# A change to a kernel

A Trainium2 kernel in Tile for eight cores. Each change is traced through the code before it is run; then its result is given, and at the end why.

## The inputs

From the reference program:

~~~python
kernel_name = 'mk_sandwich_d1_jaxref_r8_c62636'
~~~

The reference program's inputs, by name, type and shape, before any split over the cores:

~~~text
L0_attn_x: bfloat16 [16, 512, 128]
L0_attn_W_q: bfloat16 [128, 128]
L0_attn_b_q: bfloat16 [128]
L0_attn_W_k: bfloat16 [128, 128]
L0_attn_b_k: bfloat16 [128]
L0_attn_W_v: bfloat16 [128, 128]
L0_attn_b_v: bfloat16 [128]
L0_attn_W_o: bfloat16 [128, 128]
L0_attn_b_o: bfloat16 [128]
L0_attn_rel_k_table: bfloat16 [5, 8]
L0_attn_rel_v_table: bfloat16 [5, 8]
L0_ffn_router_w: bfloat16 [8, 128]
L0_ffn_router_bias: bfloat16 [8]
L0_ffn_sw1: bfloat16 [128, 256]
L0_ffn_sw3: bfloat16 [128, 256]
L0_ffn_sw2: bfloat16 [256, 128]
L0_ffn_ew1: bfloat16 [8, 128, 128]
L0_ffn_ew2: bfloat16 [8, 128, 128]
~~~

## The kernel

This version passes the check below.

~~~python
import concourse.bass as bass
from concourse import mybir
FP32 = mybir.dt.float32
BF = mybir.dt.bfloat16
AF = mybir.ActivationFunctionType
ALU = mybir.AluOpType
AX = mybir.AxisListType
H = 16
NE = 8
SCALE = 8.0 ** -0.5
EPS = 1e-5
LIMIT = 70.0
def input_shard_spec():
    return {"L0_attn_x": (("core_a", "core_b", "hbm"), None, None)}
def kernel(tc, ins, outs):
    nc = tc.nc
    out = outs[0]
    g = {k.replace("L0_attn_", "").replace("L0_ffn_", ""): v for k, v in ins.items()}
    from contextlib import ExitStack
    with ExitStack() as st:
        cpool = st.enter_context(tc.sbuf_pool(name="const", bufs=1))
        wk = st.enter_context(tc.sbuf_pool(name="work", bufs=3))
        ppool = st.enter_context(tc.sbuf_pool(name="probs", bufs=12))
        big = st.enter_context(tc.psum_pool(name="big", bufs=4))
        accp = st.enter_context(tc.psum_pool(name="accp", bufs=1))
        misc = st.enter_context(tc.psum_pool(name="misc", bufs=1))
        dpool = st.enter_context(tc.tile_pool(name="dram", bufs=1, space=bass.MemoryType.DRAM))
        def C(shape, dt, name):
            return cpool.tile(shape, dt, name=name)
        xt = C([128, 2, 516], BF, "xt")
        xall = C([128, 8, 1032], BF, "xall")
        xv = g["x"][:, :, :].rearrange("b (t p) d -> p b t d", p=128)
        w = {n: C([128, 128], BF, n) for n in ("W_q", "W_k", "W_v", "W_o")}
        rowb = C([3, 128], BF, "rowb")
        rowr = C([NE, 128], BF, "rowr")
        tabs = C([10, 8], BF, "tabs")
        bv_rep = C([128, 128], BF, "bv_rep")
        rv0_rep = C([128, 8], BF, "rv0_rep")
        def load_x(lo, n):
            t = lo % 4
            nc.sync.dma_start(out=xt[:, lo // 4, 128 * t:128 * (t + n)].rearrange("p (t d) -> p t d", d=128),
                              in_=xv[:, lo // 4, t:t + n, :])
        def xtile(b, t):
            return xt[:, b, 128 * t:128 * t + 128]
        load_x(0, 2)
        nc.scalar.dma_start(out=tabs[0:5, :], in_=g["rel_k_table"][:, :])
        nc.sync.dma_start(out=rowb[1:2, :], in_=g["b_k"][:].unsqueeze(0))
        nc.scalar.dma_start(out=w["W_k"][:], in_=g["W_k"][:, :])
        nc.sync.dma_start(out=rowb[0:1, :], in_=g["b_q"][:].unsqueeze(0))
        nc.scalar.dma_start(out=tabs[5:10, :], in_=g["rel_v_table"][:, :])
        nc.sync.dma_start(out=rowb[2:3, :], in_=g["b_v"][:].unsqueeze(0))
        nc.scalar.dma_start(out=w["W_q"][:], in_=g["W_q"][:, :])
        load_x(2, 2)
        nc.scalar.dma_start(out=w["W_v"][:], in_=g["W_v"][:, :])
        nc.sync.dma_start(out=bv_rep[:], in_=g["b_v"][:].partition_broadcast(128))
        nc.scalar.dma_start(out=rv0_rep[:], in_=g["rel_v_table"][0, :].partition_broadcast(128))
        load_x(4, 4)
        nc.sync.dma_start(out=rowr[:], in_=g["router_w"][:, :])
        ident = C([128, 128], BF, "ident")
        nc.gpsimd.memset(ident[:], 0.0)
        nc.gpsimd.affine_select(out=ident[:], in_=ident[:], pattern=[[-1, 128]], compare_op=ALU.not_equal,
                                fill=1.0, base=0, channel_multiplier=1)
        neghalf = C([128, 8], FP32, "neghalf")
        nc.gpsimd.memset(neghalf[:], -0.5)
        hm = C([128, H], FP32, "hm")
        nc.gpsimd.memset(hm[:], 1.0)
        nc.gpsimd.affine_select(out=hm[:], in_=hm[:], pattern=[[-8, H]], compare_op=ALU.is_ge,
                                fill=0.0, base=0, channel_multiplier=1)
        nc.gpsimd.affine_select(out=hm[:], in_=hm[:], pattern=[[8, H]], compare_op=ALU.is_ge,
                                fill=0.0, base=7, channel_multiplier=-1)
        vaug = C([128, 8, H, 9], BF, "vaug")
        dmy = C([128, 1], FP32, "dmy")
        tabx = C([10, H, 8], BF, "tabx")
        cols = C([128, 32], FP32, "cols")
        kb3 = C([128, 3], FP32, "kb3")
        def bias_columns():
            ps_c = misc.tile([128, 32], FP32, name="ps_c", tag="p0")
            nc.tensor.matmul(ps_c[:, 16:26], lhsT=tabx[:].rearrange("p h d -> p (h d)"),
                             rhs=ident[0:10, 0:10], start=True, stop=True)
            nc.tensor.matmul(ps_c[:, 8:11], lhsT=rowb[:], rhs=ident[0:3, 0:3], start=True, stop=True)
            nc.vector.tensor_copy(out=cols[:, 16:26], in_=ps_c[:, 16:26])
            nc.vector.tensor_copy(out=cols[:, 8:11], in_=ps_c[:, 8:11])
            nc.vector.tensor_scalar(out=kb3[:], in0=cols[:, 16:19], scalar1=cols[:, 9:10], scalar2=None, op0=ALU.add)
        def router_columns():
            ps_r = misc.tile([128, NE], FP32, name="ps_r", tag="p0")
            nc.tensor.matmul(ps_r[:], lhsT=rowr[:], rhs=ident[0:NE, 0:NE], start=True, stop=True)
            nc.vector.tensor_copy(out=cols[:, 0:8], in_=ps_r[:])
        rwT, vb3, kd = cols[:, 0:8], C([128, 3], FP32, "vb3"), C([128, 3], FP32, "kd")
        vb = C([128, H, 8], FP32, "vb")
        def late_constants():
            nc.gpsimd.memset(vaug[:, :, :, 8:9], 1.0)
            nc.gpsimd.tensor_tensor(out=vb[:], in0=bv_rep[:].rearrange("p (h d) -> p h d", d=8),
                                    in1=rv0_rep[:].unsqueeze(1).to_broadcast([128, H, 8]), op=ALU.add)
        sw1 = C([128, 256], BF, "sw1")
        sw3 = C([128, 256], BF, "sw3")
        sw2 = C([128, 2, 128], BF, "sw2")
        ew1 = C([128, NE, 128], BF, "ew1")
        ew2 = C([128, NE, 128], BF, "ew2")
        xt2 = C([128, 3, 2, 128], BF, "xt2")
        bo_rep = C([128, 128], BF, "bo_rep")
        rb_rep = C([128, NE], BF, "rb_rep")
        bones = C([128, H, 8], BF, "bones")
        pnum = C([128, H, 9], BF, "pnum")
        pden = C([128, H, 9], BF, "pden")
        identf = C([128, 128], FP32, "identf")
        sel = C([128, NE, 128], BF, "sel")
        ones = C([128, 128], BF, "ones")
        combs = C([128, 5, 2, 128], BF, "combs")
        comb = [combs[:, i, :, :] for i in range(5)]
        bos = C([128, 128], BF, "bos")
        sw2h = C([128, 2, 128], BF, "sw2h")
        rb2 = C([128, NE], FP32, "rb2")
        def early_constants():
            nc.gpsimd.memset(ones[:], 1.0)
            nc.gpsimd.tensor_copy(out=identf[:], in_=ident[:])
            nc.gpsimd.tensor_copy(out=bones[:], in_=hm[:].unsqueeze(2).to_broadcast([128, H, 8]))
            nc.gpsimd.memset(pnum[:], 0.0)
            nc.gpsimd.affine_select(out=pnum[:, :, 0:8], in_=pnum[:, :, 0:8], pattern=[[-8, H], [-1, 8]],
                                    compare_op=ALU.not_equal, fill=1.0, base=0, channel_multiplier=1)
            nc.gpsimd.memset(pden[:], 0.0)
            nc.gpsimd.tensor_scalar(out=pden[:, :, 8], in0=hm[:], scalar1=0.125, scalar2=0.0, op0=ALU.mult, op1=ALU.add)
        def sel_constant():
            for e in range(NE):
                nc.gpsimd.tensor_copy(out=sel[:, e, :], in_=ident[:, e:e + 1].to_broadcast([128, 128]))
        def later_constants():
            nc.sync.dma_start(out=w["W_o"][:], in_=g["W_o"][:, :])
            nc.sync.dma_start(out=bo_rep[:], in_=g["b_o"][:].partition_broadcast(128))
            xp = g["x"][:, :, :].rearrange("b (u p i) d -> b u p i d", u=2, p=128, i=2)
            for j in range(3):
                nc.sync.dma_start(out=xt2[:, j, :, :], in_=xp[j // 2, j % 2])
            nc.sync.dma_start(out=rb_rep[:], in_=g["router_bias"][:].partition_broadcast(128))
            nc.sync.dma_start(out=sw1[:], in_=g["sw1"][:, :])
            nc.sync.dma_start(out=sw3[:], in_=g["sw3"][:, :])
            nc.sync.dma_start(out=sw2[:], in_=g["sw2"][:, :].rearrange("(c p) d -> p c d", p=128))
            nc.sync.dma_start(out=ew1[:], in_=g["ew1"][:, :, :].rearrange("e p h -> p e h"))
            nc.sync.dma_start(out=ew2[:], in_=g["ew2"][:, :, :].rearrange("e p h -> p e h"))
        def rel_columns():
            nc.vector.tensor_scalar(out=vb3[:], in0=cols[:, 21:24], scalar1=cols[:, 10:11], scalar2=None, op0=ALU.add)
            nc.vector.tensor_scalar(out=kd[:], in0=cols[:, 16:19], scalar1=cols[:, 16:17], scalar2=None,
                                    op0=ALU.subtract)
        def last_constants():
            nc.gpsimd.tensor_scalar(out=bos[:], in0=bo_rep[:], scalar1=1.0 / 128, scalar2=0.0, op0=ALU.mult, op1=ALU.add)
            nc.gpsimd.tensor_scalar(out=rb2[:], in0=rb_rep[:], scalar1=2.0, scalar2=0.0, op0=ALU.mult, op1=ALU.add)
            nc.gpsimd.tensor_scalar(out=sw2h[:], in0=sw2[:], scalar1=0.5, scalar2=0.0, op0=ALU.mult, op1=ALU.add)
        def rstd_of(mv, n, name):
            r = wk.tile([128, n], FP32, name=name + "_r")
            nc.vector.tensor_scalar(out=mv[:, :, 1], in0=mv[:, :, 1], scalar1=EPS, scalar2=None, op0=ALU.add)
            nc.gpsimd.tensor_tensor(out=r[:], in0=mv[:, :, 1], in1=neghalf[:, 0:n], op=ALU.pow)
            return r
        def ln_stats(srcs, name):
            n = len(srcs)
            stt = wk.tile([128, n, 6], FP32, name=name + "_st")
            mv = wk.tile([128, n, 2], FP32, name=name + "_mv")
            for i, s in enumerate(srcs):
                nc.vector.bn_stats(out=stt[:, i, :], in_=s)
            for i in range(n):
                nc.vector.bn_aggr(out=mv[:, i, :], in_=stt[:, i, :])
            return mv, rstd_of(mv, n, name)
        xnT = C([128, 2, 512], BF, "xnT")
        QT = C([128, 2, 512], BF, "QT")
        K0 = C([128, 2, 512], BF, "K0")
        kpad = [C([128, H, 512], BF, f"kpad{b}") for b in range(2)]
        numT = C([128, 2, 512], BF, "numT")
        denT = C([128, 2, 512], BF, "denT")
        def head(b, t0, nt):
            n, lo = 128 * nt, 128 * t0
            mv, r = ln_stats([xtile(b, t0 + i) for i in range(nt)], "ln1")
            yield
            xn = wk.tile([128, nt, 128], BF, name="xn")
            for i in range(nt):
                nc.vector.tensor_scalar(out=xn[:, i, :], in0=xtile(b, t0 + i), scalar1=mv[:, i, 0:1],
                                        scalar2=r[:, i:i + 1], op0=ALU.subtract, op1=ALU.mult)
            if b == 0 and t0 == 0:
                nc.vector.tensor_copy(out=tabx[:], in_=tabs[:].unsqueeze(1).to_broadcast([10, H, 8]))
            pt = misc.tile([128, nt, 128], BF, name="pt", tag="m")
            for i in range(nt):
                nc.tensor.transpose(pt[:, i, :], xn[:, i, :], ident[:])
            nc.vector.tensor_copy(out=xnT[:, b, lo:lo + n], in_=pt[:].rearrange("p a c -> p (a c)"))
            yield
            pk = misc.tile([128, n], FP32, name="pk", tag="p0")
            nc.tensor.matmul(pk[:], lhsT=w["W_k"][:], rhs=xnT[:, b, lo:lo + n], start=True, stop=True)
            pq = misc.tile([128, n], FP32, name="pq", tag="p1")
            nc.tensor.matmul(pq[:], lhsT=w["W_q"][:], rhs=xnT[:, b, lo:lo + n], start=True, stop=True)
            if t0 == 0 and b == 0:
                nc.scalar.activation(out=K0[:, b, lo:lo + n], in_=pk[:], func=AF.Identity, bias=kb3[:, 0:1])
            else:
                nc.vector.tensor_scalar(out=K0[:, b, lo:lo + n], in0=pk[:], scalar1=kb3[:, 0:1],
                                        scalar2=None, op0=ALU.add)
            nc.vector.tensor_scalar(out=QT[:, b, lo:lo + n], in0=pq[:], scalar1=cols[:, 8:9],
                                    scalar2=None, op0=ALU.add)
            yield
            pv = misc.tile([128, n], FP32, name="pv", tag="m")
            for i in range(nt):
                nc.tensor.matmul(pv[:, 128 * i:128 * i + 128], lhsT=xnT[:, b, lo + 128 * i:lo + 128 * i + 128],
                                 rhs=w["W_v"][:], start=True, stop=True)
            def values():
                nc.vector.tensor_tensor(out=vaug[:, 4 * b + t0:4 * b + t0 + nt, :, 0:8],
                                        in0=pv[:].rearrange("p (t h d) -> p t h d", t=nt, d=8),
                                        in1=vb[:].unsqueeze(1).to_broadcast([128, nt, H, 8]), op=ALU.add)
            if b == 1:
                values()
            for h in range(H):
                if b == 0:
                    nc.vector.tensor_scalar(out=kpad[b][:, h, lo:lo + n], in0=K0[:, b, lo:lo + n],
                                            scalar1=hm[:, h:h + 1], scalar2=None, op0=ALU.mult)
                else:
                    nc.sync.dma_start(out=kpad[b][8 * h:8 * h + 8, h, lo:lo + n],
                                      in_=K0[8 * h:8 * h + 8, b, lo:lo + n])
                if h == 7 and b == 0:
                    values()
                    yield
        def diag(b, lo, n):
            l1 = max(lo, 1)
            z = l1 - lo
            T = wk.tile([128, 2, n], BF, name="T")
            if z:
                nc.gpsimd.memset(T[:, 1, 0:1], 0.0)
            e = nc.vector
            e.scalar_tensor_tensor(out=T[:, 0, :], in0=K0[:, b, lo:lo + n], scalar=kd[:, 2:3],
                                   in1=QT[:, b, lo:lo + n], op0=ALU.add, op1=ALU.mult)
            e.scalar_tensor_tensor(out=T[:, 1, z:n], in0=K0[:, b, l1 - 1:lo + n - 1], scalar=kd[:, 1:2],
                                   in1=QT[:, b, l1:lo + n], op0=ALU.add, op1=ALU.mult)
            pc = misc.tile([128, 2, n], FP32, name="pc", tag="m")
            for j in range(2):
                nc.tensor.matmul(pc[:, j, :], lhsT=bones[:].rearrange("p h d -> p (h d)"), rhs=T[:, j, :],
                                 start=True, stop=True)
            yield
            E = wk.tile([128, 2, n], BF, name="E")
            nc.scalar.activation(out=E[:], in_=pc[:], func=AF.Exp, scale=SCALE)
            if z:
                nc.gpsimd.memset(E[:, 1, 0:1], 0.0)
            pv = misc.tile([128, 2, n], FP32, name="pvd", tag="m")
            nc.tensor.matmul(pv[:, 0, :], lhsT=w["W_v"][:], rhs=xnT[:, b, lo:lo + n], start=True, stop=True)
            nc.tensor.matmul(pv[:, 1, z:n], lhsT=w["W_v"][:], rhs=xnT[:, b, l1 - 1:lo + n - 1], start=True, stop=True)
            t1 = wk.tile([128, n], BF, name="t1")
            if z:
                nc.gpsimd.memset(t1[:, 0:1], 0.0)
            nc.vector.scalar_tensor_tensor(out=t1[:, z:n], in0=pv[:, 1, z:n], scalar=vb3[:, 1:2], in1=E[:, 1, z:n],
                                           op0=ALU.add, op1=ALU.mult)
            nu = numT[:, b, lo:lo + n]
            nc.vector.scalar_tensor_tensor(out=nu, in0=pv[:, 0, :], scalar=vb3[:, 2:3], in1=E[:, 0, :],
                                           op0=ALU.add, op1=ALU.mult)
            nc.vector.tensor_tensor(out=nu, in0=nu, in1=t1[:], op=ALU.add)
            nc.vector.tensor_tensor(out=denT[:, b, lo:lo + n], in0=E[:, 0, :], in1=E[:, 1, :], op=ALU.add)
        units = [(0, 0, 2), (0, 256, 2), (1, 0, 2), (1, 256, 1), (1, 384, 1)]
        def attn_steps(q0, nt):
            t0 = q0 // 128
            steps = []
            for gp in range(2):
                h8 = range(8 * gp, 8 * gp + 8)
                if nt == 1:
                    steps += [[(h, kb, q0, 128) for h in h8] for kb in range(t0, -1, -1)]
                    continue
                wide = [[(4 * hg + i, kb, q0, 256) for i in range(4)] for hg in (2 * gp, 2 * gp + 1)
                        for kb in range(t0 + 1)]
                tri = [[(h, t0 + 1, q0 + 128, 128) for h in h8]]
                steps += wide + tri
            if nt == 1:
                steps = [s for kb in range(t0 + 1) for s in (steps[kb], steps[t0 + 1 + kb])]
            return [s[i * len(s) // 2:(i + 1) * len(s) // 2] for s in steps for i in range(2)]
        def scores(b, step):
            wd = step[0][3]
            S = big.tile([128, 512], FP32, name="S", tag="S")
            rel = step[0][2] - 128 * step[0][1]
            per = 512 // wd
            for i, (h, kb, q0, _) in enumerate(step):
                nc.tensor.matmul(S[:, i * wd:(i + 1) * wd], lhsT=kpad[b][:, h, 128 * kb:128 * kb + 128],
                                 rhs=QT[:, b, q0:q0 + wd], start=True, stop=True, skip_group_check=True)
            P = ppool.tile([128, 512], BF, name="P")
            ex = nc.scalar.activation(out=P[:], in_=S[:], func=AF.Exp, scale=SCALE)
            if rel <= 128:
                cut = min(wd, 129) if rel == 0 else 1
                Pb = P[:].rearrange("p (n w) -> p n w", w=wd)[:, :, 0:cut]
                nc.gpsimd.affine_select(out=Pb, in_=Pb, pattern=[[0, per], [1, cut]], compare_op=ALU.is_ge, fill=0.0,
                                        base=rel - 2, channel_multiplier=-1)
            return P, ex
        def weigh(b, u0, step, P, acc, first):
            wd = step[0][3]
            for i, (h, kb, q0, _) in enumerate(step):
                for o in range(0, wd, 128):
                    nc.tensor.matmul(acc[:, (q0 + o - u0) // 128, h, :], lhsT=P[:, i * wd + o:i * wd + o + 128],
                                     rhs=vaug[:, 4 * b + kb, h, :], start=first, stop=False, skip_group_check=True)
                    first = False
        def finish_acc(b, q0, nt, acc):
            for qt in range(nt):
                q = q0 + 128 * qt
                nc.tensor.matmul(acc[:, qt, :, :], lhsT=numT[:, b, q:q + 128], rhs=pnum[:], start=False,
                                 stop=False, skip_group_check=True)
                nc.tensor.matmul(acc[:, qt, :, :], lhsT=denT[:, b, q:q + 128], rhs=pden[:], start=False,
                                 stop=(qt == nt - 1), skip_group_check=True)
            rc = wk.tile([128, nt, H], FP32, name="rc")
            nc.vector.reciprocal(out=rc[:], in_=acc[:, :, :, 8])
            O = wk.tile([128, nt, H, 8], BF, name="O")
            nc.vector.tensor_tensor(out=O[:], in0=acc[:, :, :, 0:8],
                                    in1=rc[:].unsqueeze(3).to_broadcast([128, nt, H, 8]), op=ALU.mult)
            return O
        def transposed(src, nt, tag, dt=BF, idt=None):
            pt = misc.tile([128, nt, 128], dt, name="pt2", tag=tag)
            for i in range(nt):
                nc.tensor.transpose(pt[:, i, :], src[:, i, :], (idt or ident)[:])
            return pt
        def pause(n):
            for _ in range(n if pacing[0] else 1):
                yield
        pacing = [True]
        def ptag(j):
            return "m" if j == 4 else f"p{j % 2}"
        def silu(j, f):
            n, tag, xhT = 128 * units[j][2], ptag(j), f["xhT"]
            nt = units[j][2]
            gs = cpool.tile([128, 2, n], BF, name=f"gs{j}")
            cc = 2 // nt
            for c in range(0, 2, cc):
                p1 = misc.tile([128, 2, cc, n], FP32, name="p1", tag=tag)
                for k, ws in enumerate((sw1, sw3)):
                    for d in range(cc):
                        nc.tensor.matmul(p1[:, k, d, :], lhsT=ws[:, 128 * (c + d):128 * (c + d) + 128], rhs=xhT[:],
                                         start=True, stop=True)
                th = wk.tile([128, cc, n], BF, name="th")
                nc.scalar.activation(out=th[:], in_=p1[:, 0, :, :], func=AF.Tanh, scale=0.5)
                uu = wk.tile([128, cc, n], BF, name="uu")
                nc.vector.scalar_tensor_tensor(out=uu[:], in0=th[:], scalar=1.0, in1=p1[:, 0, :, :], op0=ALU.add,
                                               op1=ALU.mult)
                nc.vector.tensor_tensor(out=gs[:, c:c + cc, :], in0=uu[:], in1=p1[:, 1, :, :], op=ALU.mult)
            f["gs"] = gs
        def post(j, O, f, xres=None):
            b, q0, nt = units[j]
            n = 128 * nt
            tag = ptag(j)
            if xres is None:
                xres = xt2[:, j, :, :] if nt == 2 else xtile(b, q0 // 128).unsqueeze(1)
            pt = transposed(O[:].rearrange("p a h d -> p a (h d)"), nt, tag)
            OT = wk.tile([128, n], BF, name="OT")
            nc.vector.tensor_copy(out=OT[:], in_=pt[:].rearrange("p a c -> p (a c)"))
            yield
            pa = misc.tile([128, nt, 128], FP32, name="pa", tag=tag)
            for i in range(nt):
                nc.tensor.matmul(pa[:, i, :], lhsT=OT[:, i::nt], rhs=w["W_o"][:], start=True, stop=False)
                nc.tensor.matmul(pa[:, i, :], lhsT=ones[:], rhs=bos[:], start=False, stop=True)
            mv, r = ln_stats([pa[:, i, :] for i in range(nt)], "lna")
            yield
            x1 = cpool.tile([128, nt, 128], FP32, name=f"x1_{j}")
            for i in range(nt):
                nc.vector.scalar_tensor_tensor(out=x1[:, i, :], in0=pa[:, i, :], scalar=r[:, i:i + 1],
                                               in1=xres[:, i, :], op0=ALU.mult, op1=ALU.add)
            mr = cpool.tile([128, nt], FP32, name=f"mr_{j}")
            nc.gpsimd.tensor_tensor(out=mr[:], in0=mv[:, :, 0], in1=r[:], op=ALU.mult)
            mv2, r2 = ln_stats([x1[:, i, :] for i in range(nt)], "lnb")
            yield from pause(3)
            xf = wk.tile([128, nt, 128], FP32, name="xf")
            for i in range(nt):
                nc.vector.tensor_scalar(out=xf[:, i, :], in0=x1[:, i, :], scalar1=mv2[:, i, 0:1],
                                        scalar2=r2[:, i:i + 1], op0=ALU.subtract, op1=ALU.mult)
            pt = transposed(xf, nt, tag, FP32, identf)
            xfT = wk.tile([128, n], FP32, name="xfT")
            nc.vector.tensor_copy(out=xfT[:], in_=pt[:].rearrange("p a c -> p (a c)"))
            xhT = cpool.tile([128, n], BF, name=f"xhT{j}")
            if j < 4:
                nc.vector.tensor_copy(out=xhT[:], in_=xfT[:])
            else:
                nc.scalar.activation(out=xhT[:], in_=pt[:].rearrange("p a c -> p (a c)"), func=AF.Identity)
            yield
            pl = misc.tile([128, nt, NE], FP32, name="pl", tag=tag)
            for i in range(nt):
                nc.tensor.matmul(pl[:, i, :], lhsT=xfT[:, 128 * i:128 * i + 128], rhs=rwT[:], start=True, stop=True)
            t = wk.tile([128, nt, NE], FP32, name="t")
            nc.scalar.activation(out=t[:], in_=pl[:], func=AF.Tanh, scale=0.5)
            ss = wk.tile([128, nt, NE], FP32, name="ss")
            nc.vector.tensor_tensor(out=ss[:], in0=t[:], in1=rb2[:].unsqueeze(1).to_broadcast([128, nt, NE]), op=ALU.add)
            s = wk.tile([128, nt, NE], FP32, name="s")
            nc.vector.tensor_scalar(out=s[:], in0=t[:], scalar1=0.5, scalar2=0.5, op0=ALU.mult, op1=ALU.add)
            m8 = wk.tile([128, nt, 8], FP32, name="m8")
            for i in range(nt):
                nc.vector.max(out=m8[:, i, :], in_=ss[:, i, :])
            den = wk.tile([128, nt], FP32, name="den")
            sm = wk.tile([128, nt, NE], FP32, name="sm")
            for i in range(nt):
                nc.vector.scalar_tensor_tensor(out=sm[:, i, :], in0=ss[:, i, :], scalar=m8[:, i, 1:2], in1=s[:, i, :],
                                               op0=ALU.is_ge, op1=ALU.mult, accum_out=den[:, i:i + 1])
            yield from pause(2)
            alt = wk.tile([128, nt], FP32, name="alt")
            nc.gpsimd.tensor_scalar(out=alt[:], in0=den[:], scalar1=1e-9, scalar2=0.5, op0=ALU.is_le, op1=ALU.mult)
            de = wk.tile([128, nt], FP32, name="de")
            nc.vector.tensor_scalar(out=de[:], in0=den[:], scalar1=1e-9, scalar2=None, op0=ALU.add)
            nc.vector.reciprocal(out=de[:], in_=de[:])
            nc.vector.scalar_tensor_tensor(out=de[:], in0=den[:], scalar=1e-9, in1=de[:], op0=ALU.is_gt, op1=ALU.mult)
            ma = wk.tile([128, nt, NE], FP32, name="ma")
            cb = comb[j]
            for i in range(nt):
                nc.gpsimd.tensor_scalar(out=ma[:, i, :], in0=ss[:, i, :], scalar1=m8[:, i, 1:2], scalar2=alt[:, i:i + 1],
                                        op0=ALU.is_ge, op1=ALU.mult)
                nc.vector.scalar_tensor_tensor(out=cb[:, i, 0:NE], in0=sm[:, i, :], scalar=de[:, i:i + 1],
                                               in1=ma[:, i, :], op0=ALU.mult, op1=ALU.add)
            yield
            cT = cpool.tile([128, n], BF, name=f"cT{j}")
            nc.vector.tensor_copy(out=cT[:], in_=transposed(cb, nt, tag)[:].rearrange("p a c -> p (a c)"))
            crep = None
            if nt == 2:
                scr = dpool.tile([NE, n], BF, name=f"scr{j}")
                nc.sync.dma_start(out=scr[:], in_=cT[0:NE, :])
                crep = cpool.tile([128, NE, n], BF, name=f"crep{j}")
                nc.sync.dma_start(out=crep[:], in_=scr[:].partition_broadcast(128))
            f.update(x1=x1, mr=mr, xhT=xhT, cT=cT, crep=crep)
            if nt == 2:
                yield
                silu(j, f)
        def ffn(j, f, res):
            b, q0, nt = units[j]
            n = 128 * nt
            x1, mr, xhT, cT, crep = [f[k] for k in ("x1", "mr", "xhT", "cT", "crep")]
            tag = ptag(j)
            G = wk.tile([128, NE, n], BF, name="G")
            ne = 512 // n
            for e0 in range(0, NE, ne):
                es = slice(e0, e0 + ne)
                pe = big.tile([128, ne, n], FP32, name="pe", tag="S")
                for e in range(ne):
                    nc.tensor.matmul(pe[:, e, :], lhsT=ew1[:, e0 + e, :], rhs=xhT[:], start=True, stop=True)
                hh = wk.tile([128, ne, n], BF, name="hh")
                nc.scalar.activation(out=hh[:], in_=pe[:], func=AF.Gelu)
                if crep is None:
                    pcb = big.tile([128, ne, n], FP32, name="pcb", tag="S")
                    for e in range(ne):
                        nc.tensor.matmul(pcb[:, e, :], lhsT=sel[:, e0 + e, :], rhs=cT[:], start=True, stop=True)
                    nc.vector.tensor_tensor(out=G[:, es, :], in0=hh[:], in1=pcb[:], op=ALU.mult)
                else:
                    nc.vector.tensor_tensor(out=G[:, es, :], in0=hh[:], in1=crep[:, es, :], op=ALU.mult)
                if e0 + ne == NE // 2 or e0 + ne == NE:
                    yield
            if "gs" not in f:
                silu(j, f)
                yield
            gs = f["gs"]
            py = accp.tile([128, nt, 128], FP32, name="py", tag="acc")
            for i in range(nt):
                for c in range(2):
                    nc.tensor.matmul(py[:, i, :], lhsT=gs[:, c, 128 * i:128 * i + 128], rhs=sw2h[:, c, :],
                                     start=(c == 0), stop=False)
                for e in range(NE):
                    nc.tensor.matmul(py[:, i, :], lhsT=G[:, e, 128 * i:128 * i + 128], rhs=ew2[:, e, :],
                                     start=False, stop=(e == NE - 1))
            mv, r = ln_stats([py[:, i, :] for i in range(nt)], "lnc")
            yield
            k = wk.tile([128, nt], FP32, name="k")
            nc.vector.tensor_tensor(out=k[:], in0=mv[:, :, 0], in1=r[:], op=ALU.mult)
            nc.vector.scalar_tensor_tensor(out=k[:], in0=k[:], scalar=-1.0, in1=mr[:], op0=ALU.mult, op1=ALU.subtract)
            yy = wk.tile([128, nt, 128], FP32, name="yy")
            for i in range(nt):
                nc.vector.scalar_tensor_tensor(out=yy[:, i, :], in0=py[:, i, :], scalar=r[:, i:i + 1],
                                               in1=x1[:, i, :], op0=ALU.mult, op1=ALU.add)
                nc.scalar.activation(out=res[:, i, :], in_=yy[:, i, :], func=AF.Identity, bias=k[:, i:i + 1])
        bnd = C([128, 4], FP32, "bnd")
        prod = C([128, 1], BF, "prod")
        okmin = C([128, 1], BF, "okmin")
        unsafe = C([1, 1], mybir.dt.int32, "unsafe")
        def amax(o, i):
            nc.vector.tensor_reduce(out=o, in_=i, axis=AX.X, op=ALU.max, apply_absolute_value=True)
        def score_bound():
            nc.gpsimd.memset(xt[:, :, 512:516], 0.0)
            mx = C([128, 8], FP32, "mx")
            for i, src in enumerate((QT, K0)):
                for b in range(2):
                    amax(mx[:, 2 * i + b:2 * i + b + 1], src[:, b, :])
                    yield
                nc.vector.tensor_tensor(out=bnd[:, i:i + 1], in0=mx[:, 2 * i:2 * i + 1],
                                        in1=mx[:, 2 * i + 1:2 * i + 2], op=ALU.max)
            amax(bnd[:, 2:3], kd[:, 1:3])
            nc.vector.scalar_tensor_tensor(out=prod[:], in0=bnd[:, 1:2], scalar=bnd[:, 2:3], in1=bnd[:, 0:1],
                                           op0=ALU.add, op1=ALU.mult)
            yield
            pb = misc.tile([128, 1], FP32, name="pb", tag="m")
            nc.tensor.matmul(pb[:], lhsT=bones[:].rearrange("p h d -> p (h d)"), rhs=prod[:], start=True, stop=True)
            nc.vector.tensor_scalar(out=xt[:, 0, 512:513], in0=pb[:], scalar1=SCALE, scalar2=LIMIT, op0=ALU.mult,
                                    op1=ALU.is_le)
            yield
        def gather_inputs(cc):
            cc.remote_dma_broadcast_einops(xall[:], xt[:].rearrange("p b c -> p (b c)"), remote_sem=cc.sems[5],
                                           repeat="R p f -> S p R f")
            yield
        def judge(cc):
            cc.wait_inc(cc.sems[5], 16, acquire=[xall[:]])
            nc.vector.tensor_reduce(out=okmin[:], in_=xall[:, :, 512], axis=AX.X, op=ALU.min)
            pn = misc.tile([1, 1], FP32, name="pn", tag="p1")
            nc.tensor.matmul(pn[:], lhsT=okmin[:], rhs=ones[:, 0:1], start=True, stop=True)
            nc.vector.tensor_scalar(out=unsafe[:], in0=pn[:], scalar1=127.5, scalar2=None, op0=ALU.is_lt)
        def true_max_path(sp):
            xr = xall[:].rearrange("p r c -> p (r c)")
            band = sp.tile([128, 3, 4, 512], BF, name="band")
            nc.gpsimd.memset(band[:], 0.0)
            for k, (op, fill) in enumerate(((ALU.not_equal, 1.0), (ALU.not_equal, 1.0), (ALU.is_ge, -1e30))):
                nc.gpsimd.affine_select(out=band[:, k], in_=band[:, k], pattern=[[128, 4], [-1, 512]], compare_op=op,
                                        fill=fill, base=-1 if k == 1 else 0, channel_multiplier=1)
            rv = sp.tile([128, 5, 8], BF, name="rv")
            nc.sync.dma_start(out=rv[:], in_=g["rel_v_table"][:, :].partition_broadcast(128))
            dv = sp.tile([128, 2, 8], FP32, name="dv")
            nc.vector.tensor_tensor(out=dv[:], in0=rv[:, 1:3, :], in1=rv[:, 0:1, :].to_broadcast([128, 2, 8]),
                                    op=ALU.subtract)
            kd2 = sp.tile([128, 2], BF, name="kd2")
            nc.vector.tensor_copy(out=kd2[:], in_=kd[:, 1:3])
            with tc.For_i(0, 16) as ib:
                xc = sp.tile([128, 4, 128], BF, name="xc")
                nc.vector.tensor_copy(out=xc[:].rearrange("p t d -> p (t d)"), in_=xr[:, bass.ds(ib * 516, 512)])
                mv, r = ln_stats([xc[:, i, :] for i in range(4)], "ln1")
                xn = sp.tile([128, 4, 128], BF, name="sxn")
                for i in range(4):
                    nc.vector.tensor_scalar(out=xn[:, i, :], in0=xc[:, i, :], scalar1=mv[:, i, 0:1],
                                            scalar2=r[:, i:i + 1], op0=ALU.subtract, op1=ALU.mult)
                xT = sp.tile([128, 512], BF, name="sxT")
                nc.vector.tensor_copy(out=xT[:], in_=transposed(xn, 4, "m")[:].rearrange("p a c -> p (a c)"))
                qk = sp.tile([128, 2, 512], BF, name="qk")
                for i, (wn, bias) in enumerate((("W_q", cols[:, 8:9]), ("W_k", kb3[:, 0:1]))):
                    pq = misc.tile([128, 512], FP32, name="spq", tag="p0")
                    nc.tensor.matmul(pq[:], lhsT=w[wn][:], rhs=xT[:], start=True, stop=True)
                    nc.vector.tensor_scalar(out=qk[:, i, :], in0=pq[:], scalar1=bias, scalar2=None, op0=ALU.add)
                pv = misc.tile([128, 4, 128], FP32, name="spv", tag="p1")
                for i in range(4):
                    nc.tensor.matmul(pv[:, i, :], lhsT=xT[:, 128 * i:128 * i + 128], rhs=w["W_v"][:], start=True,
                                     stop=True)
                va = sp.tile([128, 4, 128], BF, name="va")
                nc.vector.tensor_tensor(out=va[:], in0=pv[:], in1=vb[:].rearrange("p h d -> p (h d)").unsqueeze(1)
                                        .to_broadcast([128, 4, 128]), op=ALU.add)
                yout = sp.tile([128, 4, 128], BF, name="yout")
                for qt in range(4):
                    O = sp.tile([128, 1, H, 8], BF, name="sO")
                    for h in range(H):
                        qm = wk.tile([128, 128], BF, name="qm")
                        nc.vector.tensor_scalar(out=qm[:], in0=qk[:, 0, 128 * qt:128 * qt + 128],
                                                scalar1=hm[:, h:h + 1], scalar2=None, op0=ALU.mult)
                        S = big.tile([128, 512], FP32, name="sS", tag="S")
                        nc.tensor.matmul(S[:], lhsT=qm[:], rhs=qk[:, 1, :], start=True, stop=True)
                        pc = misc.tile([128, 2], FP32, name="spc", tag="m")
                        nc.tensor.matmul(pc[:], lhsT=qm[:], rhs=kd2[:], start=True, stop=True)
                        s1 = sp.tile([128, 512], FP32, name="s1")
                        c2 = wk.tile([128, 2], FP32, name="c2")
                        nc.vector.tensor_copy(out=c2[:], in_=pc[:])
                        nc.vector.scalar_tensor_tensor(out=s1[:], in0=band[:, 0, qt, :], scalar=c2[:, 1:2], in1=S[:],
                                                       op0=ALU.mult, op1=ALU.add)
                        nc.vector.scalar_tensor_tensor(out=s1[:], in0=band[:, 1, qt, :], scalar=c2[:, 0:1],
                                                       in1=s1[:], op0=ALU.mult, op1=ALU.add)
                        nc.vector.tensor_tensor(out=s1[:], in0=s1[:], in1=band[:, 2, qt, :], op=ALU.add)
                        m = wk.tile([128, 1], FP32, name="smax")
                        nc.vector.tensor_reduce(out=m[:], in_=s1[:], axis=AX.X, op=ALU.max)
                        nc.vector.tensor_scalar(out=m[:], in0=m[:], scalar1=-SCALE, scalar2=None, op0=ALU.mult)
                        P = sp.tile([128, 4, 128], BF, name="sP")
                        den = wk.tile([128, 1], FP32, name="sden")
                        nc.scalar.activation(out=P[:].rearrange("p a c -> p (a c)"), in_=s1[:], func=AF.Exp,
                                             scale=SCALE, bias=m[:], accum_out=den[:])
                        pe = wk.tile([128, 2], FP32, name="spe")
                        for i in range(2):
                            nc.vector.scalar_tensor_tensor(out=s1[:], in0=P[:].rearrange("p a c -> p (a c)"),
                                                           scalar=1.0, in1=band[:, 1 - i, qt, :], op0=ALU.mult,
                                                           op1=ALU.mult, accum_out=pe[:, i:i + 1])
                        PT = sp.tile([128, 4, 128], BF, name="sPT")
                        nc.vector.tensor_copy(out=PT[:], in_=transposed(P, 4, "p1")[:])
                        pa = accp.tile([128, 8], FP32, name="spa", tag="acc")
                        for kb in range(4):
                            nc.tensor.matmul(pa[:], lhsT=PT[:, kb, :], rhs=va[:, kb, 8 * h:8 * h + 8],
                                             start=(kb == 0), stop=(kb == 3))
                        o1 = wk.tile([128, 8], FP32, name="so1")
                        nc.vector.scalar_tensor_tensor(out=o1[:], in0=dv[:, 0, :], scalar=pe[:, 0:1], in1=pa[:],
                                                       op0=ALU.mult, op1=ALU.add)
                        nc.vector.scalar_tensor_tensor(out=o1[:], in0=dv[:, 1, :], scalar=pe[:, 1:2], in1=o1[:],
                                                       op0=ALU.mult, op1=ALU.add)
                        nc.vector.reciprocal(out=den[:], in_=den[:])
                        nc.vector.tensor_scalar(out=O[:, 0, h, :], in0=o1[:], scalar1=den[:], scalar2=None,
                                                op0=ALU.mult)
                    fs = {}
                    for _ in chain(post(4, O, fs, xc[:, qt:qt + 1, :]), ffn(4, fs, yout[:, qt:qt + 1, :])):
                        pass
                nc.sync.dma_start(out=out[bass.ds(ib, 1), :, :].rearrange("b (t p) d -> p (b t) d", p=128),
                                  in_=yout[:])
        res = [C([128, nt, 128], BF, f"res{j}") for j, (b, q0, nt) in enumerate(units)]
        every = [C([128, 8, 128 * nt], BF, f"every{j}") for j, (b, q0, nt) in enumerate(units)]
        f = [{} for _ in units]
        done = object()
        def zero_kpad1():
            for h in range(H):
                (nc.vector if h < 6 else nc.gpsimd).memset(kpad[1][:, h, :], 0.0)
                yield
        def chain(*gens):
            for gen in gens:
                yield from gen
        def call(fn):
            fn()
            yield
        def advance(live):
            for e in list(live):
                for _ in range(e[1]):
                    if next(e[0], done) is done:
                        live.remove(e)
                        break
        heads = [head(0, 0, 2), head(0, 2, 2), head(1, 0, 4)]
        nc.gpsimd.memset(dmy[:], 0.0)
        nc.scalar.activation(out=dmy[:], in_=dmy[:], func=AF.Exp)
        zeros = zero_kpad1()
        with tc.manual_schedule(engines={mybir.EngineType.DVE}):
            for _ in range(6):
                next(zeros)
            next(heads[0])
            late_constants()
            next(heads[0])
            bias_columns()
            for _ in range(2):
                next(heads[0])
            next(heads[1])
            for _ in heads[0]:
                pass
            next(heads[1])
            next(heads[1])
        early_constants()
        for _ in zeros:
            pass
        nc.gpsimd.memset(combs[:], 0.0)
        plan = [(j, s, i == 0, i == len(st) - 1) for j, (b, q0, nt) in enumerate(units)
                for st in [attn_steps(q0, nt)] for i, s in enumerate(st)]
        begins = [next(k for k, p in enumerate(plan) if p[0] == j) for j in range(5)]
        extra = {0: [(chain(call(later_constants), heads[1]), 1)],
                 4: [(chain(call(rel_columns), diag(0, 0, 256)), 1)], 6: [(heads[2], 1)], 10: [(call(router_columns), 1)],
                 14: [(call(last_constants), 1)], 36: [(call(sel_constant), 1)],
                 begins[1] + 10: [(diag(0, 256, 256), 1)], begins[2] - 8: [(diag(1, 0, 256), 1)],
                 begins[3] - 4: [(diag(1, 256, 256), 1)]}
        LAG = 4
        live, held, acc = [], {}, None
        def share(cc, j):
            cc.remote_dma_broadcast_einops(every[j][:], res[j][:].rearrange("p a d -> p (a d)"),
                                           remote_sem=cc.sems[j], repeat="R p f -> S p R f")
            cc.wait_inc(cc.sems[j], 16, acquire=[every[j][:]])
            yield
        with tc.collective(replica_groups=[list(range(8))], shared_outs=[e[:] for e in every + [xall]],
                           sems=6) as cc:
            for k in range(len(plan) + LAG):
                if k < len(plan):
                    j, step, _, _ = plan[k]
                    held[k] = scores(units[j][0], step)
                if k == len(plan) - 1:
                    le = held[k][1]
                    with tc.issue_after(le.ins):
                        nc.scalar.activation(out=dmy[:], in_=dmy[:], func=AF.Gelu)
                if k >= LAG:
                    j, step, first, last = plan[k - LAG]
                    b, q0, nt = units[j]
                    if first:
                        acc = accp.tile([128, nt, H, 9], FP32, name="acc", tag="acc")
                    weigh(b, q0, step, held.pop(k - LAG)[0], acc, first)
                    if last:
                        live.append((post(j, finish_acc(b, q0, nt, acc), f[j]), 1))
                live += extra.get(k, [])
                if k == 44:
                    live.append((chain(score_bound(), gather_inputs(cc)), 1))
                if k % 2:
                    advance(live)
            pacing[0] = False
            judge(cc)
            with tc.issue_after(le.ins):
                rest = chain(*[chain(ffn(j, f[j], res[j]), share(cc, j)) for j in range(4)])
                while live:
                    advance(live)
                    next(rest, None)
                    next(rest, None)
                live = [(rest, 1), (chain(ffn(4, f[4], res[4]), share(cc, 4)), 1)]
                while live:
                    advance(live)
        oA = out[:, :, :].rearrange("(r b) (u p i) d -> b u p r (i d)", r=8, u=2, p=128, i=2)
        oB = out[:, :, :].rearrange("(r b) (t p) d -> b t p r d", r=8, p=128)
        for j in range(3):
            nc.sync.dma_start(out=oA[j // 2, j % 2], in_=every[j][:])
        for j in range(3, 5):
            nc.sync.dma_start(out=oB[1, j - 1], in_=every[j][:])
        flag = nc.values_load(unsafe[:], min_val=0, max_val=1)
        with tc.If(flag != 0):
            with tc.sbuf_pool(name="slow", bufs=1) as sp:
                true_max_path(sp)
~~~

## The check

Each version is built for the chip and then run in the instruction-level simulator with its race detector on. The run must end, and the outputs must be finite and agree with the reference within bounds. A version can fail by a data race, a semaphore race, a deadlock, NaN or inf, wrong values, a read of memory that it has not written, or a refusal by the build. The simulator fills memory that was never written with NaN and refuses most reads of bytes that still belong to an earlier tile. Tile gives a tile its slot at its first write; tiles of one tag take their slots in the order in which the code first writes them, while other ready work may be reordered; a deadlock over slots is found when the kernel is built.

## Change 1, to the kernel above

~~~diff
--- before.py
+++ after.py
@@ -608,17 +608,23 @@
             next(heads[1])
             next(heads[1])
         early_constants()
-        for _ in zeros:
-            pass
-        nc.gpsimd.memset(combs[:], 0.0)
+        def zero_combs():
+            nc.gpsimd.memset(combs[:], 0.0)
         plan = [(j, s, i == 0, i == len(st) - 1) for j, (b, q0, nt) in enumerate(units)
                 for st in [attn_steps(q0, nt)] for i, s in enumerate(st)]
         begins = [next(k for k, p in enumerate(plan) if p[0] == j) for j in range(5)]
-        extra = {0: [(chain(call(later_constants), heads[1]), 1)],
-                 4: [(chain(call(rel_columns), diag(0, 0, 256)), 1)], 6: [(heads[2], 1)], 10: [(call(router_columns), 1)],
-                 14: [(call(last_constants), 1)], 36: [(call(sel_constant), 1)],
-                 begins[1] + 10: [(diag(0, 256, 256), 1)], begins[2] - 8: [(diag(1, 0, 256), 1)],
-                 begins[3] - 4: [(diag(1, 256, 256), 1)]}
+        last_exp = [None]
+        def paced(gen):
+            while True:
+                with tc.issue_after(last_exp[0].ins):
+                    if next(gen, done) is done:
+                        return
+                yield
+        extra = [(0, call(later_constants)), (0, heads[1]), (2, paced(zeros)), (2, paced(zeros)),
+                 (8, chain(call(rel_columns), diag(0, 0, 256))), (10, heads[2]), (13, call(router_columns)),
+                 (11, paced(call(last_constants))), (13, paced(call(zero_combs))), (28, paced(call(sel_constant))),
+                 (begins[1] + 10, diag(0, 256, 256)), (begins[2] - 8, diag(1, 0, 256)),
+                 (begins[3] - 4, diag(1, 256, 256))]
         LAG = 4
         live, held, acc = [], {}, None
         def share(cc, j):
@@ -632,6 +638,7 @@
                 if k < len(plan):
                     j, step, _, _ = plan[k]
                     held[k] = scores(units[j][0], step)
+                    last_exp[0] = held[k][1]
                 if k == len(plan) - 1:
                     le = held[k][1]
                     with tc.issue_after(le.ins):
@@ -644,7 +651,7 @@
                     weigh(b, q0, step, held.pop(k - LAG)[0], acc, first)
                     if last:
                         live.append((post(j, finish_acc(b, q0, nt, acc), f[j]), 1))
-                live += extra.get(k, [])
+                live += [(gen, 1) for at, gen in extra if at == k]
                 if k == 44:
                     live.append((chain(score_bound(), gather_inputs(cc)), 1))
                 if k % 2:
~~~

### Trace

1. The hunks in the diff's order.
 - Hunk 1 drops the loop that drained `zeros` and the memset of `combs` ahead of the loop, and wraps that memset in `zero_combs()`.
 - It adds `last_exp` and the generator `paced`, and turns `extra` from a dict into a list. `later_constants` and `heads[1]` are no longer chained. The start of `diag(0,0,256)` moves 4→8, `heads[2]` 6→10, `router_columns` 10→13, `last_constants` 14→11 and `sel_constant` 36→28. Buffers touched include `kpad[1]`, `combs`, `cols`, `numT`, `denT`, `bos`, `rb2`, `sw2h`, `sel`. PSUM tags touched: `m`, `p0`, `p1`.
 - Hunk 2 stores the newest exp in `last_exp[0]`.
 - Hunk 3 appends every matching entry of the list to `live`.
 No tile is added, so pool space is unchanged.

2. Trip counts. `attn_steps(0, 2)` has, per `gp`, two wide steps and one tri step; two groups give 6, and halving gives 12. `attn_steps(256, 2)` gives (6 + 1)·2·2 = 28. Hence `begins[1]` = 12 and `begins[2]` = 40; unit 2 adds 12, so `begins[3]` = 52. The derived keys are 22, 32 and 48, all inside the loop. `advance` runs on odd k, after `live += ...`, so an entry at 11 or 13 runs on that same trip.

3. Do the remaining zeros all get written? The manual block takes six `next(zeros)`, covering h = 0 to 5 on `nc.vector`. Two `paced(zeros)` share one generator. At k = 3 they write h = 6, 7; at 5, 8 and 9; at 7, 10 and 11; at 9, 12 and 13; at 11, 14 and 15. At k = 13 the first wrapper gets `done`, and the second gets `done` from the exhausted generator; both leave `live`. They are called one after the other, so there is no re-entry. All ten planes are cleared.

4. Are the zeros traced before the diagonal blocks of `kpad[1]`? `heads[2]` enters at 10: statistics at k = 11, `xnT` at 13, `K0` and `QT` at 15. At 17 come `pv`, `values()` and the DMAs `out=kpad[b][8 * h:8 * h + 8, h, lo:lo + n]`. The last memset is traced at k = 11, six trips earlier. Tile tracks the write-after-write and makes the DMA wait on the Pool memset. The first score that reads `kpad[1]` is at k = 40. The reverse order, which would erase K, does not arise.

5. What does `issue_after` add? It gives an edge to instructions in the block on the named instruction's engine, here ACT. The paced bodies issue only `nc.gpsimd` work, so they get no edge and may be scheduled earlier than intended. That affects pacing only; data order comes from tracked accesses. Could an edge close a cycle in any case? The named exp is already traced and depends on none of the later Pool writes. `last_exp[0]` is None only before k = 0, and the first paced call is at k = 3. The `yield` in `paced` stands outside the `with`, so no context stays open over other generators.

6. `heads[1]` has had three `next` calls. Its fourth part (`pv`, `kpad[0]` for h = 0 to 7, `values()`) now comes at k = 1, and h = 8 to 15 at k = 3. Unit 1 first reads tiles 2 and 3 from k = 12 onward. The values read `pv` before the yield, so tag `m` does not stay held across it.

7. `diag(0, 0, 256)` starts later; is `numT` ready for `finish_acc`? The chain goes: k = 9 `rel_columns`, k = 11 `T` and `pc`, k = 13 `E`, `pvd`, `numT`, `denT`. Unit 0's last step is 11, so `finish_acc` is traced at k = 15 and reads `numT[:, b, q:q + 128]`. Thirteen precedes fifteen, though by only one advance. `vb3` and `kd` are written at 9, from `cols` columns set in `bias_columns`. The read is of written bytes.

8. Tag `m` has one slot, and `pc` is held across a yield from k = 11 to 13. Does another `m` tile come first between them? At 11 `heads[2]` follows `diag` in `live`, but its first part only takes statistics. At 13 `diag` comes first: `E` reads `pc`, then `pvd` is written and read; after that `heads[2]` writes `pt`. At 17 it writes its `pv`, and `diag(0, 256, 256)` begins at 23. The order is pc, pvd, pt, pv, with every reader traced before the next tile, so this chain has no cycle.

9. Tags `p0` and `p1`. At 13 `router_columns` writes `ps_r` and copies it out. At 15 `heads[2]` writes `pk` and `pq` and both are read; then `post(0)`, appended at 15 and after it in `live`, writes `pt2` and copies it to `OT`. At 17 `post(0)` writes `pa`, held until `x1` at 19. In that interval only `heads[2]` also advances, and it uses `m`. `post(1)` cannot enter until k = 43, on `p1`. No slot cycle here either.

10. Constants. `later_constants` is traced at k = 1, issuing the DMAs of `bo_rep`, `rb_rep` and `sw2`; `last_constants` at k = 11 reads them under tracked dependences. `bos` is first read by `post(0)` at 17. `rwT` is written at 13 and read by `pl` only after `pause(3)`, well past 19. `combs` is cleared at k = 13, while `cb[:, i, 0:NE]` is written after `pl` and a further `pause(2)`, so the memset cannot erase it and the untouched columns are zero when `transposed(cb, ...)` reads them. `sel` is written at 29 and read only in `ffn`, after the loop.

11. Engine legality: the moved Pool instructions touch SBUF only, which fits the Trainium skill's PSUM page, where GpSimd cannot access PSUM. Their operands are those of the earlier version. The remote sends, their semaphores and `judge` are untouched, and every paced generator has left `live` by k = 31, so none enters the final `issue_after` block.

12. Weighing: no fault was found. The riskiest moves are the late memsets of `kpad[1]`, closed by the DMAs at k = 17 following the last memset at 11, and `numT` at 13 against its read at 15. The remaining doubt is how the builder treats an `issue_after` block with nothing on ACT; the description makes it a block without edges. The forecast is a pass.

Verdict before the run: it passes the check (chance of passing: 90 in 100).

### Result

The version passed the check.

## Why change 1 passed

A near version produced NaN or inf:

~~~text
concourse.bass_interp.WorkerFailure: Worker process crashed during simulation: 1 (exit code 1), 2 (exit code 1), 3 (exit code 1), 4 (exit code 1), 5 (exit code 1), 6 (exit code 1), 7 (exit code 1), 8 (exit code 1)
Worker 1 raised bass_rust.NonfiniteError: pt2_838 has 30720 nan elements, 93.75%
(The other workers' errors are in this exception's `raised`, and on stderr.)
~~~

From that version to this one:

~~~diff
--- before.py
+++ after.py
@@ -614,9 +614,16 @@
                 for st in [attn_steps(q0, nt)] for i, s in enumerate(st)]
         begins = [next(k for k, p in enumerate(plan) if p[0] == j) for j in range(5)]
-        extra = {0: [(chain(call(later_constants), heads[1]), 1)],
-                 8: [(chain(call(rel_columns), diag(0, 0, 256)), 1)], 6: [(heads[2], 1)], 12: [(zeros, 1)], 10: [(call(router_columns), 1)],
-                 14: [(call(last_constants), 1)], 36: [(call(sel_constant), 1)], 32: [(call(zero_combs), 1)],
-                 begins[1] + 10: [(diag(0, 256, 256), 1)], begins[2] - 8: [(diag(1, 0, 256), 1)],
-                 begins[3] - 4: [(diag(1, 256, 256), 1)]}
+        last_exp = [None]
+        def paced(gen):
+            while True:
+                with tc.issue_after(last_exp[0].ins):
+                    if next(gen, done) is done:
+                        return
+                yield
+        extra = [(0, call(later_constants)), (0, heads[1]), (2, paced(zeros)), (2, paced(zeros)),
+                 (8, chain(call(rel_columns), diag(0, 0, 256))), (10, heads[2]), (13, call(router_columns)),
+                 (11, paced(call(last_constants))), (13, paced(call(zero_combs))), (28, paced(call(sel_constant))),
+                 (begins[1] + 10, diag(0, 256, 256)), (begins[2] - 8, diag(1, 0, 256)),
+                 (begins[3] - 4, diag(1, 256, 256))]
         LAG = 4
         live, held, acc = [], {}, None
@@ -632,4 +639,5 @@
                     j, step, _, _ = plan[k]
                     held[k] = scores(units[j][0], step)
+                    last_exp[0] = held[k][1]
                 if k == len(plan) - 1:
                     le = held[k][1]
@@ -644,5 +652,5 @@
                     if last:
                         live.append((post(j, finish_acc(b, q0, nt, acc), f[j]), 1))
-                live += extra.get(k, [])
+                live += [(gen, 1) for at, gen in extra if at == k]
                 if k == 44:
                     live.append((chain(score_bound(), gather_inputs(cc)), 1))
~~~

The narrow place is the clearing of `combs`. `post` writes only `cb[:, i, 0:NE]`, then `transposed(cb, nt, tag)` reads all 128 columns, so the other 120 must have been written by then.

In the near version `extra` is a dict that holds the key 32 twice, as `32: [(call(zero_combs), 1)]` and as `begins[2] - 8: [(diag(1, 0, 256), 1)]`; the later entry replaces the earlier, so `zero_combs` never joins `live`. `post(0)` writes `cb` at k = 31 and transposes it at k = 33. The memset of `combs` is traced on no trip, so unwritten bytes are read. The message fits: 30720 elements at 93.75% means 32768 = 128·2·128, and 120/128 of them are NaN. The number 838 cannot be read from the code, but `pt2` is the name `transposed` gives its tiles, and of its [128, 2, 128] sources only `cb` can still have 120 of 128 columns unwritten, so the tile is the transpose of `combs`.

Here `(13, paced(call(zero_combs)))` traces the memset at k = 13, and tracked dependences order it before the k = 31 write. The rule comes from the code's trace order and the check's NaN fill.

The near version carries a second, masked fault (not run): `heads[2]` at 6 traces its `kpad[1]` DMAs at k = 13, before the memsets of h = 6 to 15 at k = 13 to 31, which would erase those keys. Here the last memset is at k = 11 and the DMAs at k = 17.

On a chip. No chip run of this version is shown, and a pass in the simulator leaves that open.

The trace in hindsight. The forecast was right. Step 10 decided it: `combs` cleared at k = 13, columns written after `pause(2)`, recounted as k = 31 and transposed at 33. Step 4 closed the other real risk, with memsets ending at 11 and DMAs at 17. Step 12 named step 4 and `numT` as riskiest and left `combs` out, although the near run failed there. The pass settles that the builder accepts an `issue_after` block whose instructions are all on Pool; whether it adds an edge remains unshown.

To carry over. When a clearing write is moved into an interleaved list of generators, compute the trip and the position in the list for both the clear and each later partial write or full read of that buffer.
